# A change to a kernel

A Trainium2 kernel in raw Bass. Each change is traced through the code before it is run; then its result is given, and at the end why.

## The inputs

From the reference program:

~~~python
kernel_name = 'mk_perceiver_d1_seqx_r8_88a35f'
~~~

The reference program's inputs, by name, type and shape:

~~~text
x: float32 [16, 64, 256]
ctx_2048: float32 [16, 128, 256]
itok_BxS_0_1023: int32 [16, 64]
L0_xattn_W_kvc: float32 [256, 64]
L0_xattn_W_dq: float32 [256, 96]
L0_xattn_W_uq: float32 [96, 2048]
L0_xattn_W_qr: float32 [96, 1024]
L0_xattn_W_uk: float32 [64, 2048]
L0_xattn_W_kr: float32 [64, 64]
L0_xattn_W_uv: float32 [64, 2048]
L0_xattn_W_o: float32 [2048, 256]
L0_attn_W_qkv: float32 [768, 256]
L0_attn_b_qkv: float32 [768]
L0_attn_W_out: float32 [256, 256]
L0_attn_b_out: float32 [256]
L0_ffn_router_w: float32 [256, 64]
L0_ffn_router_bias: float32 [64]
L0_ffn_wg: float32 [64, 256, 64]
L0_ffn_wu: float32 [64, 256, 64]
L0_ffn_wd: float32 [64, 64, 256]
L0_ffn_swg: float32 [2, 256, 256]
L0_ffn_swu: float32 [2, 256, 256]
L0_ffn_swd: float32 [2, 256, 256]
~~~

## The kernel

This version passes the check below. Parts that the changes do not touch are left out, as marked.

~~~python
from contextlib import ExitStack
import concourse.bass as bass
from concourse import mybir
ALU = mybir.AluOpType
ACT = mybir.ActivationFunctionType
F32 = mybir.dt.float32
BF16 = mybir.dt.bfloat16
I32 = mybir.dt.int32
U32 = mybir.dt.uint32
AX = mybir.AxisListType
P = 128
NB, LQ, D = 16, 64, 256
LK = 128
N = NB * LQ
NT = N // P
BT = P // LQ
DC = D // P
H, HD = 16, 128
KVC, QC, R = 64, 96, 64
HALF = R // 2
LOOKBACK = 8
XSCALE = float((HD + R) ** -0.5)
HPAIR = H // 2
SD = D // H
ASCALE = float(SD ** -0.5)
NEG = -1e30
# ... lines 27 to 42 stand in the diff
            return stack.enter_context(nc.sbuf_tensor(name, shape, dt))
        def sem(name):
            return stack.enter_context(nc.semaphore(name))
        x_sb = sb("x_sb", [P, NT, D])
        ctx_sb = sb("ctx_sb", [P, BT, D])
# ... lines 48 to 53 left out
        rope_k_sb = sb("rope_k_sb", [P, 2, BT * LK])
# ... lines 55 to 60 left out
        QN = sb("QN", [P, H, KVC + R])
        QN_flat = QN[:, :, :].rearrange("p a b -> p (a b)")
        QT = sb("QT", [P, BT, H, LQ])
        QT_flat = QT[:, :, :, :].rearrange("p a b c -> p (a b c)")
        xpT = sb("xpT", [P, BT, HPAIR, P])
        xpT_flat = xpT[:, :, :, :].rearrange("p a b c -> p (a b c)")
        big = sb("big", [P, 8192 + H * HD])
# ... lines 68 to 77 left out
        ident = sb("ident", [P, P])
# ... lines 79 to 83 left out
        uvo_sb = sb("uvo_sb", [P, H // 4, 2, D])
# ... lines 85 to 89 left out
        e_iota = sb("e_iota", [P, E])
# ... lines 91 to 93 left out
        mv = sb("mv", [P, 2, 2])
        rstd = sb("rstd", [P, 2, 2])
        xn = sb("xn", [P, D])
# ... lines 97 to 100 left out
        kr_a = sb("kr_a", [P, BT * LK])
        kr_b = sb("kr_b", [P, BT * LK])
        kv_nat = sb("kv_nat", [P, BT, KVC + 1])
        rt_b = sb("rt_b", [P, H, R])
        x_max = sb("x_max", [P, BT, HPAIR])
        x_rec = sb("x_rec", [P, BT, HPAIR])
        xp = sb("xp", [P, BT, HPAIR, LK])
        ON = sb("ON", [P, BT, HPAIR, KVC])
        OT = sb("OT", [P, H // 4, 2, BT, LQ])
        held_p = sb("held_p", [P, NT])
# ... lines 111 to 115 left out
        qbd = sb("qbd", [P, BT, DC, P // SD, LQ])
# ... lines 117 to 121 left out
        aOT = sb("aOT", [P, 2, BT, LQ])
        xT = sb("xT", [P, DC, NT, P])
        logit = sb("logit", [P, NT, E])
# ... lines 125 to 131 stand in the diff
        row_s = sb("row_s", [P, 3, NT])
# ... lines 133 to 154 stand in the diff
            a_stat a_aggr a_veps a_rstd a_norm a_nT_pe a_nT a_qk_pe a_q a_k a_qbd a_v_pe a_v
# ... lines 156 to 167 stand in the diff
        segr = seg.rearrange("b q -> (b q)").rearrange("(t p) -> p t", p=P)
        setup_groups = []
        def setup_group(after, work, dst, src):
            setup_groups.append((after, work, dst, src))
            return len(setup_groups)
# ... lines 173 to 202 left out
        def interleave(steps, t_x, t_a):
            for kind, what in ORDER:
                t = t_x if kind == "x" else t_a
                if t is not None and (kind, what) in steps:
                    steps[(kind, what)](t)
        def run_tiles(eng, steps):
            interleave(steps, 0, None)
            interleave(steps, 1, 0)
# ... lines 211 to 239 stand in the diff
            sp.dma_start(w_uk_sb, w_uk).then_inc(ld_w1, 16)
            sp.dma_start(w_uv_sb, w_uv).then_inc(ld_w1, 16)
            sp.dma_start(w_o_sb, w_o.rearrange("(h p) d -> p h d", p=HD)).then_inc(ld_w1, 16)
            sp.dma_start(x_sb[:, :, :], xr).then_inc(ld_x, 16)
            sp.dma_start(rope_k_sb[KVC:P, :, :], rope_k).then_inc(ld_small, 16)
            sp.dma_start(rope_q_sb[:, :, :], rope_q).then_inc(ld_small, 16)
            sp.dma_start(bqk_sb[:, :], b_qkv[0:2 * D].rearrange("(c p) -> p c", p=P), allow_slow_non_contiguous=True).then_inc(ld_small, 16)
            sp.dma_start(bv_sb[:, :], b_qkv[2 * D:3 * D].rearrange("(o d) -> o d", o=1).to_broadcast([P, D])).then_inc(ld_small, 16)
            sp.dma_start(bout_sb[:, :], b_out.rearrange("(o d) -> o d", o=1).to_broadcast([P, D])).then_inc(ld_small, 16)
            sp.dma_start(rb_sb[:, :], router_b.rearrange("(o e) -> o e", o=1).to_broadcast([P, E])).then_inc(ld_r, 16)
            sp.dma_start(rw_sb[:, :, :], router_w.rearrange("(p c) e -> p c e", c=DC)).then_inc(ld_r, 16)
            sp.dma_start(ctx_sb[:, :, :], ctxr[0]).then_inc(ld_ctx, 16)
            with sp.Fori(1, NT) as t:
# ... lines 253 to 269 stand in the diff
            g.memset(ident[:, :], 0.0).then_inc(zeroed, 1)
            g.memset(ones_f[:, :], 1.0).then_inc(zeroed, 1)
            g.memset(pick[:, :, :, :], 0.0).then_inc(zeroed, 1)
            g.memset(causal[:, :, :], 0.0).then_inc(zeroed, 1)
            g.memset(half_neg[:, :], -0.5).then_inc(zeroed, 1)
            g.memset(kv_nat[:, :, KVC:KVC + 1], 1.0).then_inc(consts, 1)
            g.memset(v_nat[:, :, 2 * SD:2 * SD + 1], 1.0).then_inc(consts, 1)
            g.iota(key_iota[:, :], pattern=[[1, LK]], base=0, channel_multiplier=0,
# ... lines 278 to 284 stand in the diff
                g.affine_select(out=pick[:, b, :, :], in_=pick[:, b, :, :], compare_op=ALU.not_equal,
                                fill=1.0, base=-LQ * b, pattern=[[0, 2], [-1, LQ]],
                                channel_multiplier=1).then_inc(consts, 1)
            g.affine_select(out=causal[:, :, :], in_=causal[:, :, :], compare_op=ALU.is_ge,
                            fill=NEG, base=0, pattern=[[-LQ, BT], [-1, LQ]],
                            channel_multiplier=1).then_inc(consts, 1)
            g.affine_select(out=head_of[:, :], in_=ones_f[:, 0:P // SD], compare_op=ALU.is_ge,
                            fill=0.0, base=0, pattern=[[-SD, P // SD]],
                            channel_multiplier=1).then_inc(mask_step, 1)
            pool.wait_ge(mask_step, 1)
            g.affine_select(out=head_of[:, :], in_=head_of[:, :], compare_op=ALU.is_ge,
                            fill=0.0, base=SD - 1, pattern=[[SD, P // SD]],
                            channel_multiplier=-1).then_inc(consts, 1)
# ... lines 298 to 303 left out
                g.tensor_tensor(QN[:, 0:hh, KVC:], QN[:, 0:hh, KVC:], rt_b[:, 0:hh, :], ALU.add).then_inc(S["x_qn0"], 1)
# ... lines 305 to 317 left out
            def a_resb(t):
# ... lines 319 to 321 left out
                if isinstance(t, int) and t == 0:
                    pool.wait_ge(ld_small, 96)
                g.tensor_tensor(x_sb[:, t, :], x_sb[:, t, :], bout_sb[:, :], ALU.add).then_inc(S["a_resb"], 1)
            run_tiles(pool, {("x", 1): x_rstd, ("x", 8): x_qn,
                             ("a", 0): a_rstd, ("a", 2): a_qbd, ("a", 3): a_resb})
# ... lines 327 to 350 stand in the diff
            dist2 = rt_b[:, :, :].rearrange("p h r -> p (h r)").rearrange("p (t k) -> p t k", t=NT)
            v.tensor_tensor(dist, key_iota[:, :].unsqueeze(1).to_broadcast([P, NT, LK]),
                            seg_f[:, :].unsqueeze(2).to_broadcast([P, NT, LK]), ALU.subtract).then_inc(masks, 1)
            dve.wait_ge(masks, 2)
            v.tensor_scalar(dist2, dist, 0.0, NEG, ALU.is_gt, ALU.mult).then_inc(masks, 1)
            v.tensor_scalar(dist, dist, float(-LOOKBACK), NEG, ALU.is_lt, ALU.mult).then_inc(masks, 1)
            dve.wait_ge(masks, 4)
            v.tensor_tensor(neg_mask[:, :, :], dist, dist2, ALU.add).then_inc(masks, 1)
            dve.wait_ge(masks, 5)
            dve.wait_ge(ld_w2, 16 * W2_LOADS)
            v.tensor_scalar(w_kr_rot[:, 0:HALF], w_kr_sb[:, HALF:R], -1.0, None, ALU.mult).then_inc(masks, 1)
            v.tensor_copy(w_kr_rot[:, HALF:R], w_kr_sb[:, 0:HALF]).then_inc(masks, 1)
            def su_copy(dst, src):
                v.tensor_copy(dst, src).then_inc(su_ev, 1)
# ... lines 365 to 370 stand in the diff
                v.bn_stats(stats[:, k, :], x_sb[:, t, :]).then_inc(S[pre + "_stat"], 1)
                done(dve, pre + "_stat", t)
                v.memset(held[:, :], 0.0)
                v.bn_aggr(mv[:, k, :], stats[:, k, :]).then_inc(S[pre + "_aggr"], 1)
                done(dve, pre + "_aggr", t)
                v.tensor_scalar(rstd[:, k, 0:1], mv[:, k, 1:2], EPS, None, ALU.add).then_inc(S[pre + "_veps"], 1)
            def norm_apply(t, k, pre, dst, reader):
                done(dve, pre + "_rstd", t)
                done(dve, reader, t - 1)
                v.tensor_scalar(dst[:, :], x_sb[:, t, :], mv[:, k, 0:1], rstd[:, k, 1:2],
                                ALU.subtract, ALU.mult).then_inc(S[pre + "_norm"], 1)
# ... lines 382 to 384 left out
            def x_nT(t):
                done(dve, "x_nT_pe", t)
                done(dve, "x_qcT_pe", t - 1)
                v.tensor_copy(xnT[:, :, :], bank(1)[:, 0:DC * P].rearrange("p (c n) -> p c n", c=DC)).then_inc(S["x_nT"], 1)
            def x_qcT(t):
                done(dve, "x_qcT_pe", t)
                done(dve, "x_qr_pe", t - 1)
# ... lines 392 to 398 stand in the diff
                v.tensor_tensor(KK[KVC:P, :, :], kr_a[KVC:P, :].rearrange("p (b k) -> p b k", b=BT),
                                kr_b[KVC:P, :].rearrange("p (b k) -> p b k", b=BT), ALU.add).then_inc(S["x_kr"], 1)
            def x_rope(t):
                done(dve, "x_qr_pe", t)
                done(dve, "x_qt_pe3", t - 1)
                hh = H // 2
                for n, b in enumerate((4, 0)):
# ... lines 406 to 412 stand in the diff
                        last = v.tensor_tensor(rt_b[:, hs, lo:lo + HALF], src[:, :, hi:hi + HALF], sin, ALU.mult)
                    last.then_inc(S[f"x_sin{n}"], 1)
                done(dve, "x_sin1", t)
                v.tensor_tensor(QN[:, hh:, KVC:], QN[:, hh:, KVC:], rt_b[:, hh:, :], ALU.add).then_inc(S["x_qn1"], 1)
            def x_soft(t, b):
                s = ps[:, 2 * b:2 * b + 2, :].rearrange("p a (h k) -> p (a h) k", k=LK)
                done(dve, f"x_s{b}_pe", t)
                v.tensor_reduce(x_max[:, b, :], s, AX.X, ALU.max).then_inc(S[f"x_mx{b}"], 1)
# ... lines 421 to 468 left out
            def a_on(t):
# ... lines 470 to 475 left out
                for par in range(2):
                    rows = slice(LQ * par, LQ * par + LQ)
# ... lines 478 to 481 left out
            def a_res(t):
                done(dve, "a_y_pe", t)
                done(dve, "a_resb", t)
                v.tensor_tensor(x_sb[:, t, :], x_sb[:, t, :], bank(6)[:, 0:D], ALU.add).then_inc(S["a_res"], 1)
            run_tiles(dve, {
                ("x", 1): x_norm, ("x", 2): x_nT, ("a", 0): a_stats, ("x", 4): x_qcT, ("a", 0.5): a_norm, ("a", 1): a_nT,
                ("x", 6): x_kr, ("a", 3): a_v, ("x", 8): x_rope, ("a", 4): a_soft,
                ("x", 10): lambda t: x_soft(t, 0), ("x", 11): lambda t: x_soft(t, 1),
                ("x", 12): lambda t: x_ph(t, 0), ("x", 14): lambda t: x_ph(t, 1),
                ("x", 13): lambda t: x_on(t, 0), ("a", 6): a_on,
# ... lines 492 to 498 stand in the diff
            def link(ins):
                steps[0] += 1
                ins.then_inc(route, 1)
                dve.wait_ge(route, steps[0])
# ... lines 503 to 507 left out
            link(v.tensor_reduce(row_s[:, 0, :], logit[:, :, :], AX.X, ALU.max))
            link(v.tensor_tensor(logit[:, :, :], logit[:, :, :], over_e(row_s[:, 0, :]), ALU.subtract))
            for t in range(NT):
                link(v.max(top_v[:, t, :], biased[:, t, :]))
# ... lines 512 to 545 stand in the diff
            act.dma_start(seg_i[:, :], segr, allow_slow_non_contiguous=True).then_inc(ld_small, 16)
            for dst, src in (
                    (w_kvc_sb[:, :, :], w_kvc.rearrange("(c p) n -> p c n", p=P)),
# ... lines 549 to 557 left out
            def x_ctxT(t):
                done(act, "x_ctxT_pe", t)
                done(act, "x_kvT_pe", t - 1)
                s.copy(ctxT[:, :, :, :], bank(0).rearrange("p (c b k) -> p c b k", c=DC, b=BT)).then_inc(S["x_ctxT"], 1)
            def x_kvT(t):
                done(act, "x_kvT_pe", t)
                done(act, "x_s1_pe", t - 1)
                s.copy(KK[0:KVC, :, :], bank(2)[0:KVC, 0:BT * LK].rearrange("p (b k) -> p b k", b=BT)).then_inc(S["x_kvT"], 1)
            def x_kvn(t):
# ... lines 567 to 573 stand in the diff
                done(act, "x_qt_pe3", t - 1)
                s.copy(QN[:, :, 0:KVC], ps[:, 2:4, :].rearrange("p a (h c) -> p (a h) c", c=KVC)).then_inc(S["x_q"], 1)
# ... lines 576 to 625 left out
            for t in range(NT):
                done(act, "r_T_pe", t)
# ... lines 628 to 651 stand in the diff
            pe.wait_ge(sorted_out, DC)
            def tr(dst, src):
                return m.transpose(dst, src, ident[0:src.shape[0], 0:src.shape[0]])
            for n, (after, work, _, _) in enumerate(setup_groups):
                if max(after, n - 7) > 0:
                    pe.wait_ge(su_ev, max(after, n - 7))
# ... lines 658 to 681 left out
            def x_qcT(t):
# ... lines 683 to 688 left out
            def x_kr(t):
# ... lines 690 to 692 left out
            def x_kvn(t):
# ... lines 694 to 698 left out
            def x_q(t):
# ... lines 700 to 718 left out
            def x_s(t, b):
                if b == 0:
                    done(pe, "x_kr", t)
                for a in range(2):
# ... lines 723 to 725 left out
                    for h in range(4):
                        p = 4 * a + h
                        m.matmul(bank(2 * b + a)[:, h * LK:(h + 1) * LK],
                                 QT[:, b, 2 * p:2 * p + 2, :], KK[:, b, :], start=(h == 0), stop=False,
                                 skip_group_check=True)
# ... lines 731 to 785 left out
            def a_s(t):
                pe.wait_ge(S["a_qbd"], 4 * t + 4)
                done(pe, "a_k", t)
                for b in range(BT):
                    for p in range(HPAIR):
                        c, h = divmod(2 * p, P // SD)
                        m.matmul(bank(5 + b)[:, p * LQ:(p + 1) * LQ], qbd[:, b, c, h:h + 2, :],
                                 kT[:, c, b * LQ:(b + 1) * LQ], start=(p == 0), stop=False,
                                 skip_group_check=True)
# ... lines 795 to 805 left out
            def a_o(t):
# ... lines 807 to 809 left out
                for b in range(BT):
                    rows = slice(LQ * b, LQ * b + LQ)
# ... lines 812 to 833 left out
                ("x", 16): lambda t: x_ot(t, 0), ("x", 17): lambda t: x_ot(t, 1), ("y", 18): x_y})
            pe.wait_ge(ld_r, 32)
# ... lines 836 to 842 stand in the diff
                done(pe, "r_T", t)
                for c in range(DC):
                    last = m.matmul(bank(1)[:, t * E:(t + 1) * E], xT[:, c, t, :], rw_sb[:, c, :],
# ... lines 846 to 895 stand in the diff
    ang = np.arange(LK, dtype=np.float32)[:, None] * inv
    cos = np.concatenate([np.cos(ang)] * 2, axis=1).astype(np.float32)
    sin = np.concatenate([np.sin(ang)] * 2, axis=1).astype(np.float32)
    keys = np.stack([np.tile(cos.T, (1, BT)), np.tile(sin.T, (1, BT))], axis=1)
# ... lines 900 to 910 stand in the diff
    from concourse import mybir as _mybir
    from concourse.bass_utils import run_bass_kernel_spmd as _run
# ... lines 913 to 923 stand in the diff
~~~

## The check

Each version is built for the chip and then run in the instruction-level simulator with its race detector on. The run must end, and the outputs must be finite and agree with the reference within bounds. A version can fail by a data race, a semaphore race, a deadlock, NaN or inf, wrong values, a read of memory that it has not written, or a refusal by the build. The simulator fills memory that was never written with NaN and refuses most reads of bytes that still belong to an earlier tile. The race detector takes semaphore waits and drains, with what follows from them, as order. Queue order serves between TensorE's matmuls and transposes, except in the row-tile case below; on another engine it does not order a compute instruction's write after an earlier compute instruction's read, whatever the distance. It also counts as data races, when nothing orders them, two engines on one PSUM bank and 32-partition quadrant, reads included; two matmuls from different row tiles of one tiling mode into one bank and quadrant; and two Pool instructions in which different Q7 cores both read or both write the same 16 partitions, the cores being counted from each operand's start partition. A wait on an engine's compute instruction covers its earlier compute instructions. Most reads of SBUF or PSUM bytes last written under another tensor's name are refused, padding included.

## Change 1, to the kernel above

~~~diff
--- before.py
+++ after.py
@@ -27,16 +27,26 @@
 EPS = 1e-5
 E, F, TOPK = 64, 64, 4
 NSH, HS = 2, 256
-EG = 512 // F
-NG = E // EG
+CAP = P
+SLOTS = N * TOPK
+NBLK = (SLOTS + E * (CAP - 1)) // CAP
+QB = 4
+QBUF = 3
+NQ = -(-NBLK // (QB * QBUF)) * QBUF
+NBLK = NQ * QB
+WROW = 2 * DC * F + D // 2
+GB = 8
+CHOSEN_STEPS = 4 + 2 * NT + 1 + TOPK + 4
+EID_STEPS = CHOSEN_STEPS + 5 + 2 * (E.bit_length() - 1) + 5
+RANKS_AT, EID_AT = 1, 3
+LEAD = 2
 W2_LOADS = 6
-ROUTE_STEPS = 4 + 2 * NT + 1 + 2 * TOPK - 1 + 4
 ORDER = [("x", 1), ("y", 18), ("x", 2), ("a", 0), ("x", 3), ("x", 4), ("a", 0.5), ("x", 5), ("x", 6),
          ("x", 7), ("a", 1), ("x", 8), ("a", 2), ("a", 3), ("x", 9), ("a", 4), ("x", 10), ("x", 11),
          ("a", 5), ("x", 12), ("x", 12.5), ("a", 6), ("x", 13), ("x", 14), ("a", 7), ("x", 16),
          ("x", 15), ("a", 8), ("x", 17)]
 def build(nc, x, ctx, seg, w_kvc, w_dq, w_uq, w_qr, w_uk, w_kr, w_uv, w_o, w_qkv, b_qkv, w_out,
-          b_out, router_w, router_b, wg, wu, wd, swg, swu, swd, rope_k, rope_q, out):
+          b_out, router_w, router_b, w_exp, swg, swu, swd, rope_k, rope_q, out, xs, ys):
     stack = ExitStack()
     with stack:
         def sb(name, shape, dt=F32):
@@ -125,7 +135,8 @@
         biased = sb("biased", [P, NT, E])
         comb = sb("comb", [P, NT, E])
         chosen = sb("chosen", [P, NT, E])
-        is_j = sb("is_j", [P, NT, E])
+        picked = sb("picked", [P, NT, E])
+        slot_of = sb("slot_of", [P, NT, E])
         top_v = sb("top_v", [P, NT, 8])
         top_i = sb("top_i", [P, NT, 8], U32)
         top_f = sb("top_f", [P, NT, 8])
@@ -133,22 +144,49 @@
         silu = sb("silu", [P, 2, 512])
         hid = sb("hid", [P, 2, 512])
         hidT = sb("hidT", [P, 2, 512])
-        comb_g = comb[:, :, :].rearrange("p t (r e) -> p t r e", e=EG)
         GW = 512 * DC
-        gbuf = [big[:, 3 * GW * k:3 * GW * (k + 1)] for k in range(2)]
+        shared = big[:, 0:3 * GW]
+        part_iota = sb("part_iota", [P, 1])
+        tri = sb("tri", [P, P], BF16)
+        ones_b = sb("ones_b", [P, P], BF16)
+        slot_f = sb("slot_f", [P, TOPK, NT])
+        slot_u = sb("slot_u", [P, TOPK, NT], U32)
+        gate_j = sb("gate_j", [P, TOPK, NT])
+        cnt_i = sb("cnt_i", [P, 2, E], I32)
+        cnt_f = sb("cnt_f", [P, 3, E])
+        eid_col = sb("eid_col", [P, 1])
+        eid_i = sb("eid_i", [1, P], I32)
+        w_blk = big[:, 3 * GW:3 * GW + QBUF * QB * WROW].rearrange("p (k j n) -> p k j n", k=QBUF, j=QB)
+        spare = big[:, 3 * GW + QBUF * QB * WROW:]
+        sil_q = spare[:, 0:QB * F].rearrange("p (j f) -> p j f", j=QB)
+        hid_q = spare[:, 256:256 + 2 * QB * F].rearrange("p (j r f) -> p j r f", j=QB, r=2)
+        hT_q = spare[:, 768:768 + QB * P]
+        chosen_b = sb("chosen_b", [P, NT, E], BF16)
+        ZW = 2048
+        zeros = big[:, 3 * GW:3 * GW + ZW]
+        x_blk = [QT_flat[:, 1024:2048], xpT_flat[:, 0:1024], xpT_flat[:, 1024:2048]]
+        y_blk = [QN_flat[:, 0:1024], QN_flat[:, 1024:2048], QT_flat[:, 0:1024]]
+        xT_q = rt_b[:, :, :].rearrange("p h r -> p (h r)")
+        x3 = xp[:, :, :, :].rearrange("p a b c -> p (a b c)").rearrange("p (t d) -> p t d", t=NT)
+        is_all = qbd[:, :, :, :, :].rearrange("p a b c d -> p (a b c d)").rearrange(
+            "p (j t e) -> p j t e", j=TOPK, t=NT)
+        y_got = uvo_sb[:, :, :, :].rearrange("p a b c -> p (a b c)").rearrange("p (k d) -> p k d", k=GB)
         ps = stack.enter_context(nc.psum_tensor("ps", [P, 8, 512], F32))
         def bank(b):
             return ps[:, b, :]
         ld_r = sem("ld_r")
-        ld_g = [sem("ld_g0"), sem("ld_g1")]
-        route, route_ex = sem("route"), sem("route_ex")
-        ld_x, ld_ctx, ld_w1, ld_w2, ld_small, ld_ffn, ld_wd, st_out = (sem(n) for n in (
-            "ld_x", "ld_ctx", "ld_w1", "ld_w2", "ld_small", "ld_ffn", "ld_wd", "st_out"))
+        ld_shared, zero_done, scattered = (sem(n) for n in ("ld_shared", "zero_done", "scattered"))
+        route, route_ex, rank_pe, eid_pe, slots_ready, eid_ready = (sem(n) for n in (
+            "route", "route_ex", "rank_pe", "eid_pe", "slots_ready", "eid_ready"))
+        ld_q = [sem(f"ld_q{k}") for k in range(QBUF)]
+        st_y = [sem(f"st_y{k}") for k in range(QBUF)]
+        got = [sem(f"got{k}") for k in range(GB)]
+        ld_x, ld_ctx, ld_w1, ld_w2, ld_small, st_out = (sem(n) for n in (
+            "ld_x", "ld_ctx", "ld_w1", "ld_w2", "ld_small", "st_out"))
         zeroed, consts, masks, mask_step = (sem(n) for n in ("zeroed", "consts", "masks", "mask_step"))
         su_pe, su_ev, sorted_out = sem("su_pe"), sem("su_ev"), sem("sorted_out")
         names = """x_stat x_aggr x_veps x_rstd x_norm x_nT_pe x_nT x_ctxT_pe x_ctxT x_kvT_pe x_kvT
-            x_qcT_pe x_qcT x_kr_pe x_kra x_krb x_kr x_kvn_pe x_kvn x_q_pe x_q x_qr_pe x_cos0 x_cos1
-            x_sin0 x_sin1 x_qn0 x_qn1 x_qt_pe0 x_qt_pe1 x_qt_pe2 x_qt_pe3 x_qt0 x_qt1 x_qt2 x_qt3
+            x_qcT_pe x_qcT x_kr_pe x_krb x_kr x_kvn_pe x_kvn x_q_pe x_q x_qr_pe x_sin0 x_sin1 x_qn0 x_qn1 x_qt_pe0 x_qt_pe1 x_qt_pe2 x_qt_pe3 x_qt0 x_qt1 x_qt2 x_qt3
             x_s0_pe x_s1_pe x_mx0 x_mx1 x_sub0 x_sub1 x_exp0 x_exp1
             x_pl0_pe x_ph0_pe x_pl1_pe x_ph1_pe x_pl0 x_ph0 x_pl1 x_ph1
             x_o0_pe x_o1_pe x_rec0 x_rec1 x_on0 x_on1 x_ot0_pe x_ot1_pe x_ot0 x_ot1 x_y_pe x_res
@@ -156,12 +194,16 @@
             a_s_pe a_mx a_sub a_exp a_pl_pe a_ph_pe a_pl a_ph a_o_pe a_rec a_on a_ot_pe a_ot
             a_y_pe a_res a_resb
             r_stat r_aggr r_veps r_rstd r_norm r_T_pe r_T r_l_pe""".split()
-        names += ["f_gu_pe", "f_silu", "f_hid", "f_comb", "f_hT_pe", "f_hT", "f_y_pe", "f_acc"]
+        names += ["f_gu_pe", "f_silu", "f_hid", "f_hT_pe", "f_hT", "f_y_pe", "f_acc", "q_xT_pe", "q_xT",
+                  "q_up_pe", "q_silu", "q_hid", "q_hT_pe", "q_hT", "q_down_pe", "q_y", "combined"]
         S = {n: sem(n) for n in names}
         def done(eng, name, t):
             if isinstance(t, int) and t < 0:
                 return
             eng.wait_ge(S[name], t + 1)
+        ZEROS = NBLK * CAP * D // P // ZW
+        def g_not_first(g):
+            return not isinstance(g, int) or g >= QBUF
         xr = x.rearrange("b q d -> (b q) d").rearrange("(t p) d -> p t d", p=P)
         outr = out.rearrange("b q d -> (b q) d").rearrange("(t p) d -> p t d", p=P)
         ctxr = ctx.rearrange("(t b) k d -> t k b d", b=BT)
@@ -211,29 +253,27 @@
             with eng.Fori(2, NT) as t:
                 interleave(steps, t, t - 1)
             interleave(steps, None, NT - 1)
-        def gates(k):
-            b = gbuf[k]
-            return b[:, 0:GW], b[:, GW:2 * GW], b[:, 2 * GW:3 * GW].rearrange("p (n d) -> p n d", d=D)
-        def load_shared(sp):
-            gate, up, down = gates(0)
-            for dst, src in ((gate, swg), (up, swu)):
-                sp.dma_start(dst.rearrange("p (s n) -> p s n", s=NSH),
-                             src.rearrange("s (p c) h -> p s (c h)", c=DC)).then_inc(ld_g[0], 16)
-            sp.dma_start(down, swd.rearrange("s (n p) d -> p (s n) d", p=P)).then_inc(ld_g[0], 16)
-        def load_group(sp, k, r):
-            gate, up, down = gates(k)
-            for dst, src in ((gate, wg), (up, wu)):
-                src = src.rearrange("(r e) (p c) f -> r p e (c f)", e=EG, c=DC)
-                sp.dma_start(dst.rearrange("p (e n) -> p e n", e=EG), src[r]).then_inc(ld_g[k], 16)
-            src = wd.rearrange("(r n j) f d -> r (j f) n d", n=EG // 2, j=2)
-            sp.dma_start(down, src[r]).then_inc(ld_g[k], 16)
-        def run_units(eng, step):
-            for tile in range(NT):
-                step(tile, 0, tile)
-            with eng.Fori(0, NG // 2) as i:
-                for k in range(2):
-                    for tile in range(NT):
-                        step(NT * (2 * i + 1 + k) + tile, (2 * i + 1 + k, (1 + k) % 2), tile)
+        def halves(buf):
+            return buf[:, 0:GW], buf[:, GW:2 * GW], buf[:, 2 * GW:3 * GW].rearrange("p (n d) -> p n d", d=D)
+        def run_quads(eng, step):
+            for g in range(QBUF):
+                step(g, g, 0)
+            with eng.Fori(1, NQ // QBUF - 1) as i:
+                for k in range(QBUF):
+                    step(QBUF * i + k, k, i)
+            for g in range(NQ - QBUF, NQ):
+                step(g, g % QBUF, g // QBUF)
+        def shared_hidden(eng, ops, u):
+            k = u % 2
+            done(eng, "f_silu", u)
+            done(eng, "f_hT_pe", u - 2)
+            done(eng, "f_hid", u - 1)
+            ops.tensor_tensor(hid[:, k, :], silu[:, k, :], bank(2 + k), ALU.mult).then_inc(S["f_hid"], 1)
+        def shared_result(eng, ops, u):
+            done(eng, "f_y_pe", u)
+            done(eng, "f_acc", u - 1)
+            ops.tensor_tensor(x_sb[:, u, :], x_sb[:, u, :], bank(6)[:, 0:D],
+                              ALU.add).then_inc(S["f_acc"], 1)
         @block.sync
         def _(sp):
             sp.dma_start(w_uq_sb, w_uq).then_inc(ld_w1, 16)
@@ -253,17 +293,32 @@
                 done(sp, "x_ctxT_pe", t - 1)
                 sp.dma_start(ctx_sb[:, :, :], ctxr[t]).then_inc(ld_ctx, 16)
             sp.wait_ge(su_ev, len(setup_groups))
-            load_shared(sp)
-            load_group(sp, 1, 0)
-            with sp.Fori(0, NG // 2 - 1) as i:
-                for k in range(2):
-                    done(sp, "f_y_pe", NT * (2 * i + k) + NT - 1)
-                    load_group(sp, k, 2 * i + k + 1)
-            done(sp, "f_y_pe", NT * (NG - 2) + NT - 1)
-            load_group(sp, 0, NG - 1)
-            done(sp, "f_acc", NT * (NG + 1) - 1)
-            sp.dma_start(outr, x_sb[:, :, :]).then_inc(st_out, 16)
-            sp.wait_ge(st_out, 16)
+            gate, up, down = halves(shared)
+            for dst, src in ((gate, swg), (up, swu)):
+                sp.dma_start(dst.rearrange("p (s n) -> p s n", s=NSH),
+                             src.rearrange("s (p c) h -> p s (c h)", c=DC)).then_inc(ld_shared, 16)
+            sp.dma_start(down, swd.rearrange("s (n p) d -> p (s n) d", p=P)).then_inc(ld_shared, 16)
+            sp.wait_ge(su_ev, len(setup_groups) + 1)
+            xs_flat = xs.rearrange("(p r) d -> p (r d)", p=P)
+            for n in range(ZEROS):
+                sp.dma_start(xs_flat[:, n * ZW:(n + 1) * ZW], zeros).then_inc(zero_done, 16)
+            def load_quad(g, k, _):
+                if g_not_first(g):
+                    done(sp, "q_down_pe", g - QBUF)
+                for j in range(QB):
+                    e = sp.value_load(eid_i[0:1, bass.ds(QB * g + j, 1)], min_val=0, max_val=E - 1)
+                    sp.dma_start(w_blk[:, k, j, :], w_exp[bass.ds(e, 1), :, :].rearrange("o p n -> p (o n)")).then_inc(ld_q[k], 16)
+                if isinstance(g, int) and g == 0:
+                    sp.wait_ge(scattered, 16 * TOPK * NT)
+                sp.dma_start(x_blk[k].rearrange("p (j d) -> p j d", j=QB),
+                             xs.rearrange("(g j p) d -> g p j d", j=QB, p=P)[g]).then_inc(ld_q[k], 16)
+            sp.wait_ge(zero_done, 16 * ZEROS)
+            sp.wait_ge(eid_ready, 1)
+            run_quads(sp, load_quad)
+            for t in range(NT):
+                done(sp, "combined", TOPK * t + TOPK - 1)
+                sp.dma_start(outr[:, t, :], x_sb[:, t, :]).then_inc(st_out, 16)
+            sp.wait_ge(st_out, 16 * NT)
         @block.gpsimd
         def _(pool):
             g = nc.gpsimd
@@ -278,7 +333,12 @@
                    allow_small_or_imprecise_dtypes=True).then_inc(consts, 1)
             g.iota(e_iota[:, :], pattern=[[1, E]], base=0, channel_multiplier=0,
                    allow_small_or_imprecise_dtypes=True).then_inc(consts, 1)
-            pool.wait_ge(zeroed, 5)
+            g.memset(ones_b[:, :], 1.0).then_inc(zeroed, 1)
+            g.iota(part_iota[:, :], pattern=[[0, 1]], base=0, channel_multiplier=1,
+                   allow_small_or_imprecise_dtypes=True).then_inc(consts, 1)
+            pool.wait_ge(zeroed, 6)
+            g.affine_select(out=tri[:, :], in_=ones_b[:, :], compare_op=ALU.is_ge, fill=0.0,
+                            base=-1, pattern=[[1, P]], channel_multiplier=-1).then_inc(consts, 1)
             g.affine_select(out=ident[:, :], in_=ident[:, :], compare_op=ALU.not_equal, fill=1.0,
                             base=0, pattern=[[-1, P]], channel_multiplier=1).then_inc(consts, 1)
             for b in range(BT):
@@ -327,24 +387,31 @@
             for t in range(NT):
                 done(pool, "r_veps", t)
                 g.tensor_tensor(rstd[:, 0, 1:2], rstd[:, 0, 0:1], half_neg[:, :], ALU.pow).then_inc(S["r_rstd"], 1)
-            def weigh(u, group, tile):
-                done(pool, "f_hid", u)
-                if isinstance(group, int):
-                    g.memset(held_p[:, tile:tile + 1], 0.0).then_inc(S["f_comb"], 1)
-                    return
-                done(pool, "f_hT_pe", u - 2)
-                if tile == 0:
-                    pool.wait_ge(route, ROUTE_STEPS)
-                h = hid[:, tile % 2, :].rearrange("p (e f) -> p e f", e=EG)
-                r, _ = group
-                g.tensor_tensor(h, h, comb_g[:, tile, r - 1, :].unsqueeze(2).to_broadcast([P, EG, F]),
-                                ALU.mult).then_inc(S["f_comb"], 1)
-            run_units(pool, weigh)
+            pool.wait_ge(zero_done, 16 * ZEROS)
+            pool.wait_ge(slots_ready, 1)
+            for t in range(NT):
+                for j in range(TOPK):
+                    g.indirect_dma_start(
+                        out=xs, out_offset=bass.IndirectOffsetOnAxis(ap=slot_u[:, j, t:t + 1], axis=0),
+                        in_=x3[:, t, :], in_offset=None).then_inc(scattered, 16)
+            def store_quad(gq, k, _):
+                done(pool, "q_y", gq)
+                pool.dma_start(ys.rearrange("(g j p) d -> g p j d", j=QB, p=P)[gq],
+                               y_blk[k].rearrange("p (j d) -> p j d", j=QB)).then_inc(st_y[k], 16)
+            run_quads(pool, store_quad)
+            for k in range(QBUF):
+                pool.wait_ge(st_y[k], 16 * (NQ // QBUF))
+            for n in range(TOPK * NT):
+                t, j = divmod(n, TOPK)
+                done(pool, "combined", n - GB)
+                g.indirect_dma_start(
+                    out=y_got[:, n % GB, :], out_offset=None, in_=ys,
+                    in_offset=bass.IndirectOffsetOnAxis(ap=slot_u[:, j, t:t + 1], axis=0)).then_inc(got[n % GB], 16)
         @block.vector
         def _(dve):
             v = nc.vector
             dve.wait_ge(ld_small, 96)
-            dve.wait_ge(consts, 9)
+            dve.wait_ge(consts, 11)
             v.tensor_copy(seg_f[:, :], seg_i[:, :]).then_inc(masks, 1)
             dve.wait_ge(masks, 1)
             dist = xp[:, 0, :, :].rearrange("p h k -> p (h k)").rearrange("p (t k) -> p t k", t=NT)
@@ -365,6 +432,8 @@
             for n, (_, _, dst, src) in enumerate(setup_groups):
                 dve.wait_ge(su_pe, n + 1)
                 su_copy(dst, src)
+            dve.wait_ge(su_ev, len(setup_groups))
+            v.memset(zeros, 0.0).then_inc(su_ev, 1)
             def norm_stats(t, k, pre, before):
                 done(dve, before, t) if before else dve.wait_ge(ld_x, 16)
                 v.memset(held[:, :], 0.0)
@@ -392,7 +461,7 @@
                 v.tensor_copy(qcT[:, :], bank(3)[0:QC, 0:P]).then_inc(S["x_qcT"], 1)
             def x_kr(t):
                 done(dve, "x_kr_pe", t)
-                v.tensor_tensor(kr_a[KVC:P, :], bank(0)[KVC:P, 0:BT * LK], rope_k_sb[KVC:P, 0, :], ALU.mult).then_inc(S["x_kra"], 1)
+                v.tensor_tensor(kr_a[KVC:P, :], bank(0)[KVC:P, 0:BT * LK], rope_k_sb[KVC:P, 0, :], ALU.mult)
                 v.tensor_tensor(kr_b[KVC:P, :], bank(0)[KVC:P, BT * LK:2 * BT * LK], rope_k_sb[KVC:P, 1, :], ALU.mult).then_inc(S["x_krb"], 1)
                 done(dve, "x_krb", t)
                 done(dve, "x_s1_pe", t - 1)
@@ -406,7 +475,7 @@
                     src = bank(b).rearrange("p (h r) -> p h r", h=hh)
                     hs = slice(hh * n, hh * n + hh)
                     cos = rope_q_sb[:, 0, :].unsqueeze(1).to_broadcast([P, hh, R])
-                    v.tensor_tensor(QN[:, hs, KVC:], src, cos, ALU.mult).then_inc(S[f"x_cos{n}"], 1)
+                    v.tensor_tensor(QN[:, hs, KVC:], src, cos, ALU.mult)
                     done(dve, f"x_qn{n}", t - 1)
                     for lo, hi in ((0, HALF), (HALF, 0)):
                         sin = rope_q_sb[:, 1, lo:lo + HALF].unsqueeze(1).to_broadcast([P, hh, HALF])
@@ -492,7 +561,9 @@
                 ("x", 15): lambda t: x_on(t, 1), ("a", 8): a_res, ("y", 18): x_res})
             for t in range(NT):
                 norm_stats(t, 0, "r", "a_res")
-                norm_apply(t, 0, "r", xn, "r_T_pe")
+                done(dve, "r_rstd", t)
+                v.tensor_scalar(x3[:, t, :], x_sb[:, t, :], mv[:, 0, 0:1], rstd[:, 0, 1:2],
+                                ALU.subtract, ALU.mult).then_inc(S["r_norm"], 1)
             dve.wait_ge(S["r_l_pe"], NT)
             dve.wait_ge(ld_r, 32)
             steps = [0]
@@ -512,34 +583,81 @@
                 link(v.max_index(top_i[:, t, :], top_v[:, t, :], biased[:, t, :]))
             link(v.tensor_copy(top_f[:, :, :], top_i[:, :, :]))
             for j in range(TOPK):
-                dst = chosen if j == 0 else is_j
-                link(v.tensor_tensor(dst[:, :, :], e_iota[:, :].unsqueeze(1).to_broadcast([P, NT, E]),
+                link(v.tensor_tensor(is_all[:, j, :, :], e_iota[:, :].unsqueeze(1).to_broadcast([P, NT, E]),
                                      over_e(top_f[:, :, j]), ALU.is_equal))
-                if j > 0:
-                    link(v.tensor_tensor(chosen[:, :, :], chosen[:, :, :], is_j[:, :, :], ALU.add))
+            link(v.tensor_tensor(chosen[:, :, :], is_all[:, 0, :, :], is_all[:, 1, :, :], ALU.add))
+            link(v.tensor_tensor(picked[:, :, :], is_all[:, 2, :, :], is_all[:, 3, :, :], ALU.add))
+            link(v.tensor_tensor(chosen[:, :, :], chosen[:, :, :], picked[:, :, :], ALU.add))
+            link(v.tensor_copy(chosen_b[:, :, :], chosen[:, :, :]))
+            assert steps[0] == CHOSEN_STEPS, steps
+            for u in range(LEAD):
+                shared_hidden(dve, v, u)
+            dve.wait_ge(rank_pe, 1)
+            link(v.tensor_copy(cnt_i[:, 0, :], bank(5)[:, 0:E]))
+            link(v.tensor_scalar(cnt_i[:, 1, :], cnt_i[:, 0, :], CAP - 1, None, ALU.add))
+            link(v.tensor_scalar(cnt_i[:, 0, :], cnt_i[:, 1, :], CAP.bit_length() - 1, None, ALU.logical_shift_right))
+            link(v.tensor_copy(cnt_f[:, 2, :], cnt_i[:, 0, :]))
+            link(v.tensor_copy(cnt_f[:, 0, :], cnt_i[:, 0, :]))
+            src, step = 0, 1
+            while step < E:
+                dst = 1 - src
+                v.tensor_copy(cnt_f[:, dst, 0:step], cnt_f[:, src, 0:step]).then_inc(route, 1)
+                steps[0] += 1
+                link(v.tensor_tensor(cnt_f[:, dst, step:], cnt_f[:, src, step:], cnt_f[:, src, 0:E - step], ALU.add))
+                src, step = dst, 2 * step
+            ends = cnt_f[:, src, :]
+            firsts = cnt_f[:, 1 - src, :]
+            link(v.tensor_tensor(firsts, ends, cnt_f[:, 2, :], ALU.subtract))
+            link(v.tensor_scalar(cnt_f[:, 2, :], ends, part_iota[:, 0:1], None, ALU.is_le))
+            link(v.tensor_reduce(eid_col[:, :], cnt_f[:, 2, :], AX.X, ALU.add))
+            link(v.tensor_scalar(eid_col[:, :], eid_col[:, :], float(E - 1), None, ALU.min))
+            link(v.tensor_scalar(firsts, firsts, float(CAP), None, ALU.mult))
+            assert steps[0] == EID_STEPS, steps
+            link(v.tensor_tensor(slot_of[:, :, :], bank(7).rearrange("p (t e) -> p t e", t=NT),
+                                 firsts.unsqueeze(1).to_broadcast([P, NT, E]), ALU.add))
+            for j in range(TOPK):
+                link(v.tensor_tensor(picked[:, :, :], is_all[:, j, :, :], slot_of[:, :, :], ALU.mult))
+                link(v.tensor_reduce(slot_f[:, j, :], picked[:, :, :], AX.X, ALU.add))
+            v.tensor_copy(slot_u[:, :, :], slot_f[:, :, :]).then_inc(slots_ready, 1)
+            dve.wait_ge(eid_pe, 1)
+            v.tensor_copy(eid_i[:, :], bank(5)[0:1, 0:P]).then_inc(eid_ready, 1)
+            for u in range(LEAD, NT):
+                shared_hidden(dve, v, u)
+                shared_result(dve, v, u - 2)
+            shared_result(dve, v, NT - 2)
+            shared_result(dve, v, NT - 1)
             dve.wait_ge(route_ex, 1)
             link(v.tensor_tensor(comb[:, :, :], chosen[:, :, :], logit[:, :, :], ALU.mult))
             link(v.tensor_reduce(row_s[:, 1, :], comb[:, :, :], AX.X, ALU.add))
             link(v.reciprocal(row_s[:, 2, :], row_s[:, 1, :]))
             link(v.tensor_tensor(comb[:, :, :], comb[:, :, :], over_e(row_s[:, 2, :]), ALU.mult))
-            assert steps[0] == ROUTE_STEPS, steps
-            def expert(u, group, tile):
-                k = tile % 2
-                done(dve, "f_silu", u)
-                done(dve, "f_hT_pe", u - 2)
-                v.tensor_tensor(hid[:, k, :], silu[:, k, :], bank(2 + k), ALU.mult).then_inc(S["f_hid"], 1)
-                if isinstance(u, int) and u < 2:
-                    return
-                add_result(u - 2, (tile - 2) % NT)
-            def add_result(u, tile):
-                done(dve, "f_y_pe", u)
-                done(dve, "f_acc", u - 1)
-                v.tensor_tensor(x_sb[:, tile, :], x_sb[:, tile, :], bank(6 + tile % 2)[:, 0:D],
-                                ALU.add).then_inc(S["f_acc"], 1)
-            run_units(dve, expert)
-            last_u = NT * (NG + 1)
-            for u in (last_u - 2, last_u - 1):
-                add_result(u, u % NT)
+            for j in range(TOPK):
+                link(v.tensor_tensor(picked[:, :, :], is_all[:, j, :, :], comb[:, :, :], ALU.mult))
+                link(v.tensor_reduce(gate_j[:, j, :], picked[:, :, :], AX.X, ALU.add))
+            def quad(g, k, i):
+                done(dve, "q_silu", g)
+                done(dve, "q_hT_pe", g - 1)
+                up = bank(2).rearrange("p (j w f) -> p j w f", j=QB, w=2)[:, :, 1, :]
+                v.tensor_tensor(hid_q, sil_q.unsqueeze(2).to_broadcast([P, QB, 2, F]),
+                                up.unsqueeze(2).to_broadcast([P, QB, 2, F]), ALU.mult).then_inc(S["q_hid"], 1)
+                if not (isinstance(g, int) and g < 1):
+                    y_copy(g - 1, (k - 1) % QBUF, i if k else i - 1)
+                done(dve, "q_hT_pe", g)
+                done(dve, "q_down_pe", g - 1)
+                v.tensor_copy(hT_q, bank(3)).then_inc(S["q_hT"], 1)
+            def y_copy(g, k, i):
+                done(dve, "q_down_pe", g)
+                if g_not_first(g):
+                    dve.wait_ge(st_y[k], 16 * i)
+                v.tensor_copy(y_blk[k].rearrange("p (a n) -> p a n", a=2), ps[:, 4:6, :]).then_inc(S["q_y"], 1)
+            run_quads(dve, quad)
+            y_copy(NQ - 1, QBUF - 1, NQ // QBUF - 1)
+            for n in range(TOPK * NT):
+                t, j = divmod(n, TOPK)
+                dve.wait_ge(got[n % GB], 16 * (n // GB + 1))
+                done(dve, "combined", n - 1)
+                v.scalar_tensor_tensor(x_sb[:, t, :], y_got[:, n % GB, :], gate_j[:, j, t:t + 1], x_sb[:, t, :],
+                                       ALU.mult, ALU.add).then_inc(S["combined"], 1)
         @block.scalar
         def _(act):
             s = nc.scalar
@@ -567,7 +685,7 @@
                 done(act, "x_kvn_pe", t)
                 done(act, "x_o1_pe", t - 1)
                 if isinstance(t, int) and t == 0:
-                    act.wait_ge(consts, 9)
+                    act.wait_ge(consts, 11)
                 s.copy(kv_nat[:, :, 0:KVC], bank(1)[:, 0:BT * KVC].rearrange("p (b c) -> p b c", b=BT)).then_inc(S["x_kvn"], 1)
             def x_q(t):
                 done(act, "x_q_pe", t)
@@ -628,24 +746,34 @@
                 s.copy(xT[:, :, t, :], bank(0)[:, 0:DC * P].rearrange("p (c n) -> p c n", c=DC)).then_inc(S["r_T"], 1)
             act.wait_ge(route, 4)
             s.activation(logit[:, :, :], logit[:, :, :], ACT.Exp).then_inc(route_ex, 1)
-            def expert(u, group, tile):
-                k = tile % 2
+            def turned(u):
+                done(act, "f_hT_pe", u)
+                done(act, "f_y_pe", u - 2)
+                s.copy(hidT[:, u % 2, :], bank(4)).then_inc(S["f_hT"], 1)
+            for u in range(NT):
                 done(act, "f_gu_pe", u)
                 done(act, "f_hid", u - 2)
-                s.activation(silu[:, k, :], bank(k), ACT.Silu).then_inc(S["f_silu"], 1)
-                if isinstance(u, int) and u < 1:
-                    return
-                turn(u - 1, 1 - k)
-            def turn(u, k):
-                done(act, "f_hT_pe", u)
-                done(act, "f_y_pe", u - 2)
-                s.copy(hidT[:, k, :], bank(4 + k)).then_inc(S["f_hT"], 1)
-            run_units(act, expert)
-            turn(NT * (NG + 1) - 1, 1)
+                s.activation(silu[:, u % 2, :], bank(u % 2), ACT.Silu).then_inc(S["f_silu"], 1)
+                if u > 0:
+                    turned(u - 1)
+            turned(NT - 1)
+            def xT_copy(g):
+                done(act, "q_xT_pe", g)
+                done(act, "q_up_pe", g - 1)
+                s.copy(xT_q.rearrange("p (a n) -> p a n", a=2), ps[:, 0:2, :]).then_inc(S["q_xT"], 1)
+            def quad(g, k, i):
+                done(act, "q_up_pe", g)
+                done(act, "q_hid", g - 1)
+                gate = bank(2).rearrange("p (j w f) -> p j w f", j=QB, w=2)[:, :, 0, :]
+                s.activation(sil_q, gate, ACT.Silu).then_inc(S["q_silu"], 1)
+                if not (isinstance(g, int) and g == NQ - 1):
+                    xT_copy(g + 1)
+            xT_copy(0)
+            run_quads(act, quad)
         @block.tensor
         def _(pe):
             m = nc.tensor
-            pe.wait_ge(consts, 9)
+            pe.wait_ge(consts, 11)
             pe.wait_ge(ld_w1, 64)
             pe.wait_ge(ld_w2, 16 * W2_LOADS)
             pe.wait_ge(masks, 7)
@@ -836,7 +964,7 @@
             for t in range(NT):
                 done(pe, "r_norm", t)
                 done(pe, "r_T", t - 1)
-                odd_even = xn[:, :].rearrange("p (n c) -> p c n", c=DC)
+                odd_even = x3[:, t, :].rearrange("p (n c) -> p c n", c=DC)
                 for c in range(DC):
                     last = tr(bank(0)[:, c * P:(c + 1) * P], odd_even[:, c, :])
                 last.then_inc(S["r_T_pe"], 1)
@@ -846,50 +974,105 @@
                                     start=(c == 0), stop=(c == DC - 1))
                 last.then_inc(S["r_l_pe"], 1)
             pe.wait_ge(route, 1)
-            def up_products(u, group, tile):
-                k = tile % 2
-                buf = 0 if isinstance(group, int) else group[1]
-                if tile == 0:
-                    if isinstance(group, int):
-                        pe.wait_ge(ld_g[0], 48)
-                    else:
-                        pe.wait_ge(ld_g[buf], 24 * (group[0] - buf) + 48)
+            pe.wait_ge(ld_shared, 48)
+            def up_products(u):
+                k = u % 2
                 done(pe, "f_silu", u - 2)
                 done(pe, "f_hid", u - 2)
-                gate, up, _ = gates(buf)
+                gate, up, _ = halves(shared)
                 for w, b in ((gate, k), (up, 2 + k)):
-                    w = w.rearrange("p (s c n) -> p c s n", s=NSH if isinstance(group, int) else EG, c=DC)
+                    w = w.rearrange("p (s c n) -> p c s n", s=NSH, c=DC)
                     for c in range(DC):
-                        last = m.matmul(bank(b), xT[:, c, tile, :], w[:, c, :, :], start=(c == 0), stop=(c == DC - 1))
+                        last = m.matmul(bank(b), xT[:, c, u, :], w[:, c, :, :], start=(c == 0), stop=(c == DC - 1))
                 last.then_inc(S["f_gu_pe"], 1)
-            def down_products(u, buf, tile):
-                k = tile % 2
+            def down_products(u):
+                k = u % 2
                 done(pe, "f_hT", u)
-                done(pe, "f_acc", u - 2)
-                _, _, down = gates(buf)
+                done(pe, "f_acc", u - 1)
+                _, _, down = halves(shared)
                 for n in range(4):
-                    last = m.matmul(bank(6 + k)[:, 0:D], hidT[:, k, n * P:(n + 1) * P], down[:, n, :],
+                    last = m.matmul(bank(6)[:, 0:D], hidT[:, k, n * P:(n + 1) * P], down[:, n, :],
                                     start=(n == 0), stop=(n == 3))
                 last.then_inc(S["f_y_pe"], 1)
-            def turn_hidden(u, tile):
-                k = tile % 2
-                done(pe, "f_comb", u)
-                done(pe, "f_hT", u - 2)
+            def turn_hidden(u):
+                done(pe, "f_hid", u)
+                done(pe, "f_hT", u - 1)
                 for n in range(4):
-                    last = tr(bank(4 + k)[:, n * P:(n + 1) * P], hid[:, k, n * P:(n + 1) * P])
+                    last = tr(bank(4)[:, n * P:(n + 1) * P], hid[:, u % 2, n * P:(n + 1) * P])
                 last.then_inc(S["f_hT_pe"], 1)
-            def expert(u, group, tile):
-                up_products(u, group, tile)
-                buf = 0 if isinstance(group, int) else group[1]
-                if not (isinstance(u, int) and u < 2):
-                    down_products(u - 2, buf if tile >= 2 else 1 - buf, (tile - 2) % NT)
-                if not (isinstance(u, int) and u < 1):
-                    turn_hidden(u - 1, (tile - 1) % NT)
-            run_units(pe, expert)
-            last_u = NT * (NG + 1)
-            down_products(last_u - 2, 0, NT - 2)
-            turn_hidden(last_u - 1, NT - 1)
-            down_products(last_u - 1, 0, NT - 1)
+            def ranks():
+                pe.wait_ge(route, CHOSEN_STEPS)
+                m.matmul(bank(7), tri[:, :], chosen_b[:, :, :], start=True, stop=False, skip_group_check=True)
+                for t in range(NT - 1):
+                    later = NT - 1 - t
+                    m.matmul(bank(7)[:, (t + 1) * E:], ones_b[:, :],
+                             chosen_b[:, t, :].unsqueeze(1).to_broadcast([P, later, E]),
+                             start=False, stop=(t == NT - 2), skip_group_check=True)
+                for t in range(NT):
+                    last = m.matmul(bank(5)[:, 0:E], ones_b[:, :], chosen_b[:, t, :],
+                                    start=(t == 0), stop=(t == NT - 1))
+                last.then_inc(rank_pe, 1)
+            for u in range(NT):
+                up_products(u)
+                if u == RANKS_AT:
+                    ranks()
+                if u == EID_AT:
+                    pe.wait_ge(route, EID_STEPS)
+                    m.matmul(bank(5)[0:1, 0:P], eid_col[:, :], ident[:, :], start=True, stop=True).then_inc(eid_pe, 1)
+                if u >= 2:
+                    down_products(u - 2)
+                if u >= 1:
+                    turn_hidden(u - 1)
+            down_products(NT - 2)
+            turn_hidden(NT - 1)
+            down_products(NT - 1)
+            def turn_tokens(g, k, i):
+                pe.wait_ge(ld_q[k], 16 * (QB + 1) * (i + 1))
+                done(pe, "q_xT", g - 1)
+                for j in range(QB):
+                    tokens = x_blk[k][:, j * D:(j + 1) * D].rearrange("p (n c) -> p c n", c=DC)
+                    for c in range(DC):
+                        n = DC * j + c
+                        last = tr(bank(n // 4)[:, (n % 4) * P:(n % 4 + 1) * P], tokens[:, c, :])
+                last.then_inc(S["q_xT_pe"], 1)
+            def up_blocks(g, k):
+                done(pe, "q_xT", g)
+                done(pe, "q_hid", g - 1)
+                for j in range(QB):
+                    for c in range(DC):
+                        last = m.matmul(bank(2)[:, j * P:(j + 1) * P], xT_q[:, (DC * j + c) * P:(DC * j + c + 1) * P],
+                                        w_blk[:, k, j, c * P:(c + 1) * P], start=(c == 0), stop=(c == DC - 1))
+                last.then_inc(S["q_up_pe"], 1)
+            def down_blocks(g, k):
+                done(pe, "q_hT", g)
+                done(pe, "q_y", g - 1)
+                for j in range(QB):
+                    for h in range(2):
+                        rows = slice(F * h, F * h + F)
+                        n = 2 * j + h
+                        last = m.matmul(bank(4 + n // 4)[:, (n % 4) * P:(n % 4 + 1) * P],
+                                        hT_q[rows, j * P:(j + 1) * P], w_blk[rows, k, j, 2 * DC * F:],
+                                        start=True, stop=True)
+                last.then_inc(S["q_down_pe"], 1)
+            def turn_block_hidden(g):
+                done(pe, "q_hid", g)
+                done(pe, "q_hT", g - 1)
+                for j in range(QB):
+                    last = tr(bank(3)[:, j * P:(j + 1) * P], hid_q[:, j, :, :])
+                last.then_inc(S["q_hT_pe"], 1)
+            def quad(g, k, i):
+                up_blocks(g, k)
+                if not (isinstance(g, int) and g == NQ - 1):
+                    turn_tokens(g + 1, (k + 1) % QBUF, i if k < QBUF - 1 else i + 1)
+                if not (isinstance(g, int) and g < 1):
+                    down_blocks(g - 1, (k - 1) % QBUF)
+                turn_block_hidden(g)
+            done(pe, "f_hid", NT - 1)
+            done(pe, "f_silu", NT - 1)
+            pe.wait_ge(eid_ready, 1)
+            turn_tokens(0, 0, 0)
+            run_quads(pe, quad)
+            down_blocks(NQ - 1, QBUF - 1)
 def rope_tables():
     import numpy as np
     inv = (1.0 / np.float32(10000.0) ** (np.arange(HALF, dtype=np.float32) / np.float32(HALF))).astype(np.float32)
@@ -900,11 +1083,15 @@
     signed = np.concatenate([-sin[:, :HALF], sin[:, HALF:]], axis=1)
     latents = np.stack([np.tile(cos[:LQ], (BT, 1)), np.tile(signed[:LQ], (BT, 1))], axis=1)
     return np.ascontiguousarray(keys), np.ascontiguousarray(latents)
+def expert_rows(wg, wu, wd):
+    import numpy as np
+    ins = np.concatenate([wg.reshape(E, P, DC, F), wu.reshape(E, P, DC, F)], axis=3).reshape(E, P, 2 * DC * F)
+    down = wd.reshape(E, F, 2, D // 2).transpose(0, 2, 1, 3).reshape(E, P, D // 2)
+    return np.ascontiguousarray(np.concatenate([ins, down], axis=2))
 _INS = ["x", "ctx_2048", "itok_BxS_0_1023", "L0_xattn_W_kvc", "L0_xattn_W_dq", "L0_xattn_W_uq",
         "L0_xattn_W_qr", "L0_xattn_W_uk", "L0_xattn_W_kr", "L0_xattn_W_uv", "L0_xattn_W_o",
         "L0_attn_W_qkv", "L0_attn_b_qkv", "L0_attn_W_out", "L0_attn_b_out", "L0_ffn_router_w",
-        "L0_ffn_router_bias", "L0_ffn_wg", "L0_ffn_wu", "L0_ffn_wd", "L0_ffn_swg", "L0_ffn_swu",
-        "L0_ffn_swd"]
+        "L0_ffn_router_bias", "experts", "L0_ffn_swg", "L0_ffn_swu", "L0_ffn_swd"]
 def kernel(**inputs):
     import numpy as _np
     import concourse.bacc as _bacc
@@ -913,11 +1100,14 @@
     nc = _bacc.Bacc("TRN2", target_bir_lowering=False, num_devices=1)
     arrays, args = {}, []
     tables = dict(zip(("rope_keys", "rope_latents"), rope_tables()))
-    for name in _INS + list(tables):
+    tables["experts"] = expert_rows(*(_np.asarray(inputs["L0_ffn_" + n]) for n in ("wg", "wu", "wd")))
+    for name in _INS + ["rope_keys", "rope_latents"]:
         a = _np.ascontiguousarray(inputs[name] if name in inputs else tables[name])
         arrays[f"in_{name}_dram"] = a
         args.append(nc.dram_tensor(f"in_{name}_dram", a.shape, _mybir.dt.from_np(a.dtype), kind="ExternalInput").ap())
     out = nc.dram_tensor("out_0_dram", (NB, LQ, D), _mybir.dt.float32, kind="ExternalOutput").ap()
-    build(nc, *args, out)
+    rows = [nc.dram_tensor(name, (NBLK * CAP, D), _mybir.dt.float32, kind="Internal").ap()
+            for name in ("expert_tokens", "expert_results")]
+    build(nc, *args, out, *rows)
     r = _run(nc, [arrays], core_ids=[0])
     return r.results[0]["out_0_dram"]
~~~

### Trace

Step 1, hunks in order, no judgement.
- Constants: CAP 128, QB 4, QBUF 3, WROW, GB 8, step counts; `build` takes `w_exp`, `xs`, `ys`.
- Buffers: `picked`, `slot_of`, `tri`, `ones_b`, slot, count and expert-id tiles; views of `big`, `QT`, `QN`, `xpT`, `rt_b`, `xp`, `qbd`, `uvo_sb`.
- Semaphores: `zero_done`, `scattered`, `ld_q`, `st_y`, `got`, `rank_pe`, `eid_pe`, `q_*`; `x_kra` and `x_cos*` go.
- Helpers: `run_quads`, `shared_hidden`, `shared_result`.
- SP: shared load, zeroing `xs`, expert loads by `value_load`, per-tile output.
- Pool: two constants, scatter, store, gather.
- DVE: zero memset, `x3`, routing, quads, combine.
- ACT: silu and copies of banks 0-2.
- PE: bank 6 only for shared down, ranks in banks 7 and 5, quads in banks 0-5.
- Host: `expert_rows`, internal DRAM tensors.

Step 2, sizes. NBLK starts at (4096 + 64*127)//128 = 95; NQ = ceil(95/12)*3 = 24; NBLK = 96. WROW = 256 + 128 = 384. In `big`: shared 0..3072, `w_blk` 3072..7680, spare 7680..10240, of which 1280 are used. `big` is 8192 + 2048 = 10240. `QT`, `QN`, `xpT`, `xp` and `qbd` hold 2048 words each, which matches their views; `rt_b` holds 1024 for `xT_q`. Views stay under the owning tensor's name.

Step 3, counts. CHOSEN_STEPS = 4+16+1+4+4 = 29; the printed links after top_f are four compares, three adds and one copy, which is 8. EID_STEPS = 29+5+12+5 = 51; five links, six scan trips of two, five links. `consts` gains `part_iota` and `tri`, 9 to 11; `zeroed` gains one, 5 to 6. All agree.

Step 4, zeroing. Does the memset of `zeros` hit weights still being read? `dve.wait_ge(su_ev, len(setup_groups))` follows every setup copy, each of which waited on PE. SP waits for len+1. ZEROS = 96*128*256/128/2048 = 12. Pool waits `zero_done` 192 before scattering, and SP waits it before overwriting that region with `w_blk`. Ordered.

Step 5, rank arithmetic. `tri` against `chosen_b` starts bank 7 over all 512 columns; later ones-matmuls add earlier tiles' counts with start=False, where the bits are set. Bank 5 gets totals. The scan ends with src = 0; `firsts` = ends minus counts. Slots stay below 95*128. `logical_shift_right` by 7 divides the rounded integer by 128. The expert of block p is the number of ends <= p, capped at 63. The scan's copy lacks its own wait, yet the next linked add's wait covers it.

Step 6, does the rank section lock up against the shared expert? DVE runs shared_hidden for u = 0, 1 and then waits `rank_pe`. PE reaches ranks after up_products(1), whose only needs are negative indices. At u=2 PE needs f_hid 0 and f_hT 0, both available. At u=3 it needs f_hid 1, then route 51, then raises `eid_pe`. Only then does down_products(1) need f_acc 0, which DVE gives after eid_ready and shared_hidden(2). ACT's silu 2 and 3 need f_hid 0 and 1. Progress continues at u=4: f_hid 2 and f_acc 1 come in turn. No cycle.

Step 7, expert loads. g = 0,1,2 load without a wait after `eid_ready`; the x load of g=0 waits `scattered` 512, the full 32 scatters. At g=3 the wait is q_down_pe >= 1, after both `w_blk[0]` and `x_blk[0]` were read by PE. Each trip adds 80 to `ld_q[k]`, and `16 * (QB + 1) * (i + 1)` asks for 80, 160, up to 640 at i=7. turn_tokens(g+1) from k=2 uses i+1, which is right.

Step 8, quad handshakes. Bank 2: PE writes, ACT reads the gate half, DVE waits `q_silu` before reading the up half, PE waits `q_hid` g-1. Banks 0-1: PE waits `q_xT`. Bank 3: PE waits `q_hT` g-1. Banks 4-5 against DVE: `done(pe, "q_y", g - 1)`. For y_blk at g=3, i=1: `st_y[0]` >= 16, the store of g=0. For the Fori's first trip k=0, y_copy(2) waits 16*0, harmless. The last y_copy(23) waits 112, seven stores.

Step 9, matmuls within down_blocks. Quoted: `rows = slice(F * h, F * h + F)`, `n = 2 * j + h`, `bank(4 + n // 4)[:, (n % 4) * P:...]`, operands `hT_q[rows, ...]` and `w_blk[rows, k, j, ...]`. Are two row tiles kept in separate banks? For j=0: h=0 uses partitions 0-63, n=0, bank 4 columns 0-127; h=1 uses partitions 64-127, n=1, bank 4 columns 128-255. For j=1, n=2 and 3, bank 4 again. For j=2 and 3, n = 4..7, bank 5, with the same alternation. M is 128, so each output covers all four quadrants.
So consecutive K=64 matmuls sit in row tiles 0 and 64 of one tiling mode and write the same bank and quadrants. The Trainium skill's PSUM page says that different row tiles may not access one bank at the same time, that software must synchronise them, and that disjoint columns still collide. Queue order does not serve under the check between row tiles of one tiling mode that write the same bank and quadrant. Between n=0 and n=1 there is no wait at all; only the last matmul increments `q_down_pe`. No line closes this: it is a data race, first met in down_blocks(0), on every run.

Step 10, is the row position real? The Trainium skill's TensorE page takes the row from where the operands start in SBUF, here 0 and 64, with K = 64. Bank choice depends on n//4, which never separates h=0 from h=1. The finding stands.

Step 11, the rest. Gather slots reuse after `combined` n-8; `got` waits 16*(n//8+1) match one outstanding DMA per slot. Output DMA waits combined 4t+4. The weight layout agrees: ins rows are d = 2p + c with gate then up; down rows are h*64+f. Dropping `x_cos` leaves order through `x_sin`, issued later on DVE; the Pool rope lines are left out. Values look right.

Step 12, weighing. Numbers, counts and handshakes hold. The certain fault is the pair of row tiles sharing bank 4, then bank 5, in each down_blocks call. Nothing printed earlier is seen to fail before it. The forecast is that the race detector reports a PSUM conflict between two TensorE matmuls.

Verdict before the run: it fails with a data race (chance of passing: 8 in 100).

### Result

The version failed with a data race.

~~~text
PsumBankConflict: PSUM bank conflict (core 0): PE WRITE(ps) and the earlier PE WRITE(ps) both use PSUM bank 4, partitions 0-31, and nothing orders them: the earlier instruction is PE instruction #1566 and engine PE is only synchronized with PE instructions through #1549. PSUM collision: two Tensor Engine matmuls from different row tiles (stationary operands at SBUF partitions 0 and 64, tiling mode 64x128) write the same PSUM bank quadrant (partitions 0-127 and 0-127) without ordering. The PE array runs different row tiles of one tiling mode concurrently; on trn2 this is NRT error 1004 (PSUM_COLLISION) at 4 or more fp32 columns per matmul and silently wrong sums at 1-2 columns.
Prior Instruction I-3280 :  PE Matmult wait:S[q_hT]>=1 out=[dt.float32@ps_set+2048:[[4096, 128], [1, 128]]] in=[dt.float32@big_set+3328:[[10240, 64], [1, 128]], dt.float32@big_set+8448:[[10240, 64], [1, 128]]] start_tensor_calc=True stop_tensor_calc=True tile_size=(64, 128) tile_position=(0, 0) 
Current Instruction I-3281 :  PE Matmult out=[dt.float32@ps_set+2176:[[4096, 128], [1, 128]]] in=[dt.float32@big_set+658688:[[10240, 64], [1, 128]], dt.float32@big_set+663808:[[10240, 64], [1, 128]]] start_tensor_calc=True stop_tensor_calc=True tile_size=(64, 128) tile_position=(64, 0) 
~~~

## Trying a fix

Step 9 found this fault. PE instruction #1566 is I-3281, `n` = 1 at tile_position (64, 0), against I-3280, `n` = 0 at (0, 0); offsets 2176 and 2048 both lie in bank 4. This repair gives each `h` its own bank, and `y_copy` then has to restore the `(j, h)` column order.

~~~diff
--- before.py
+++ after.py
@@ -650,5 +650,6 @@
                 if g_not_first(g):
                     dve.wait_ge(st_y[k], 16 * i)
-                v.tensor_copy(y_blk[k].rearrange("p (a n) -> p a n", a=2), ps[:, 4:6, :]).then_inc(S["q_y"], 1)
+                v.tensor_copy(y_blk[k].rearrange("p (j h n) -> p h j n", j=QB, h=2),
+                              ps[:, 4:6, :].rearrange("p h (j n) -> p h j n", j=QB)).then_inc(S["q_y"], 1)
             run_quads(dve, quad)
             y_copy(NQ - 1, QBUF - 1, NQ // QBUF - 1)
@@ -1050,6 +1051,5 @@
                     for h in range(2):
                         rows = slice(F * h, F * h + F)
-                        n = 2 * j + h
-                        last = m.matmul(bank(4 + n // 4)[:, (n % 4) * P:(n % 4 + 1) * P],
+                        last = m.matmul(bank(4 + h)[:, j * P:(j + 1) * P],
                                         hT_q[rows, j * P:(j + 1) * P], w_blk[rows, k, j, 2 * DC * F:],
                                         start=True, stop=True)
~~~

Row tile 0 now writes only bank 4 and row tile 64 only bank 5, four blocks of 128 columns each, so a bank never sees both. The copy places bank 4 + h, column block j, at words (2j + h) * 128 of `y_blk`, the order stored before. Semaphore counts and space stay as they were. The remaining risks are the copy's three free dimensions and a later fault in the quads, the combine or the values that the stopped run had not reached. Chance of passing: 85 in 100.

The patched version passed the check.

The run confirms the repair in the simulator; the patched version was not run on a chip. The patch cures the fault: each row tile keeps to its own bank, with no wait added and no part of the change given up. The text above the patch says "#1566 is I-3281", but the message reads "the earlier instruction is PE instruction #1566", which is I-3280. The two hunks were tested only together.

## Why change 1 failed

The rule goes by bank and quadrant, so disjoint columns do not help; it stands in the message and in the Trainium skill's PSUM page. Before the change, the down products took all 128 partitions of `hidT` and `down`, so no two row tiles were in play there.

The fault is real on a chip: the PSUM page reports error 1004 at 4 or more fp32 columns per matmul, and these have 128. The pair on a chip: not run.

The trace in hindsight. The forecast was right, and by the real cause. Steps 9 and 10 decided it, and both hold.

Recounted: NBLK 95, NQ 24, NBLK 96, WROW 384, ZEROS 12, 29 and 51 route steps, the last `y_copy`'s `st_y` wait 112, `ld_q` up to 640. Each agrees with the code. The summary in step 1 leaves out that ACT also copies bank 4, in `turned`, and that Pool also fills `ones_b`.

The setup reads in step 4 and the Pool rope lines in step 11 rest partly on left-out lines. The patched version keeps the zeroing, rank, quad handshake and gather lines unchanged, so its pass settles those doubts for the simulator only.

To carry over. When a change issues matmuls on fewer than 128 rows whose operands start at different partitions (here K=64 at 0 and 64), compute the PSUM bank and quadrants that each one writes: different row tiles of one tiling mode need different banks, different quadrants or an ordering between them, and disjoint columns of one bank and quadrant are not enough.
